# A change to a kernel

A Trainium2 kernel in Tile. Each change is traced through the code before it is run; then its result is given, and at the end why.

## The inputs

From the reference program:

~~~python
kernel_name = 'mk_cond_resid_d1_seqx_r4_d36b50'
def setup_inputs(seed: int=0):
    np.random.seed(seed)
    _w = jnp.asarray
    def _rec_inputs():
        import jax
        import jax.numpy as jnp
        _rk = jax.random.key(seed)
        x = -0.0005207 + 1.001 * jax.random.normal(jax.random.fold_in(_rk, 1), (8, 512, 256), jnp.float32)
        _lenS = 512 - jax.random.randint(jax.random.fold_in(_rk, 7), (8,), 0, max(1, 512 // 4) + 1, jnp.int32)
        _lenS2 = 512 - jax.random.randint(jax.random.fold_in(_rk, 8), (8,), 0, max(1, 512 // 4) + 1, jnp.int32)
        fside_Bx8_0 = jax.random.uniform(jax.random.fold_in(_rk, 11), (8, 8), jnp.float32, 0.0, 0.556406)
        condB_sharedgateprob = jax.random.uniform(jax.random.fold_in(_rk, 12), (8,), jnp.float32, 0.0, 0.794948)
        return (x, fside_Bx8_0, condB_sharedgateprob)
    x, fside_Bx8_0, condB_sharedgateprob = _rec_inputs()
    def _L0_cond_setup():
        import jax, jax.numpy as jnp
        import numpy as np
        E, B, S, D, F = (8, 2, 256, 256, 1024)
        key = jax.random.key(seed)
        ks = jax.random.split(key, 9)
        sc_d = 1.0 / np.sqrt(D)
        sc_f = 1.0 / np.sqrt(F)
        hidden_states = jax.random.normal(ks[0], (B, S, D), dtype=jnp.float32)
        gating_probs = jax.nn.softmax(jax.random.normal(ks[1], (B, E), dtype=jnp.float32), axis=-1)
        shared_gate_prob = jax.nn.sigmoid(jax.random.normal(ks[2], (B, 1), dtype=jnp.float32))
        Wg = jax.random.normal(ks[3], (E, D, F), dtype=jnp.float32) * sc_d
        Wu = jax.random.normal(ks[4], (E, D, F), dtype=jnp.float32) * sc_d
        Wd = jax.random.normal(ks[5], (E, F, D), dtype=jnp.float32) * sc_f
        Sg = jax.random.normal(ks[6], (D, F), dtype=jnp.float32) * sc_d
        Su = jax.random.normal(ks[7], (D, F), dtype=jnp.float32) * sc_d
        Sd = jax.random.normal(ks[8], (F, D), dtype=jnp.float32) * sc_f
        return {'hidden_states': hidden_states, 'gating_probs': gating_probs, 'shared_gate_prob': shared_gate_prob, 'Wg': Wg, 'Wu': Wu, 'Wd': Wd, 'Sg': Sg, 'Su': Su, 'Sd': Sd}
    _L0_cond_all = _L0_cond_setup()
    _L0_cond_in = {k: v for k, v in _L0_cond_all.items() if k in ('Wg', 'Wu', 'Wd', 'Sg', 'Su', 'Sd')}
    del _L0_cond_all
    return {'x': x, 'fside_Bx8_0': fside_Bx8_0, 'condB_sharedgateprob': condB_sharedgateprob, 'L0_cond_Wg': _L0_cond_in['Wg'], 'L0_cond_Wu': _L0_cond_in['Wu'], 'L0_cond_Wd': _L0_cond_in['Wd'], 'L0_cond_Sg': _L0_cond_in['Sg'], 'L0_cond_Su': _L0_cond_in['Su'], 'L0_cond_Sd': _L0_cond_in['Sd']}
~~~

## The kernel

This version passes the check below.

~~~python
from contextlib import ExitStack
import concourse.bass as bass
import concourse.tile as tile
from concourse import mybir
from concourse.bass import ts
from concourse.masks import make_identity
from concourse._compat import with_exitstack
F32 = mybir.dt.float32
AF = mybir.ActivationFunctionType
ALU = mybir.AluOpType
PSUM = bass.MemoryType.PSUM
@with_exitstack
def kernel_body(
    ctx: ExitStack,
    tc: tile.TileContext,
    x: bass.AP,
    gates: bass.AP,
    shared_gate: bass.AP,
    Wg: bass.AP,
    Wu: bass.AP,
    Wd: bass.AP,
    Sg: bass.AP,
    Su: bass.AP,
    Sd: bass.AP,
    out: bass.AP,
):
    nc = tc.nc
    B, S, D = x.shape
    E, _, F = Wg.shape
    P = 128
    HS = S // 2
    NT = S // P
    NE = E + 1
    NR = 4
    NH = B // NR
    C8 = (0.0, 0.5, -0.5, 1.0, -1.0, 2.0, -2.0, 4.0)
    CD = (0.0, 1.0, -1.0, 2.0)
    const = ctx.enter_context(tc.tile_pool(name="const", bufs=1))
    wpool = ctx.enter_context(tc.tile_pool(name="w", bufs=5))
    upool = ctx.enter_context(tc.tile_pool(name="u", bufs=4))
    fpool = ctx.enter_context(tc.tile_pool(name="wf", bufs=4))
    xpool = ctx.enter_context(tc.tile_pool(name="x4", bufs=4))
    vpool = ctx.enter_context(tc.tile_pool(name="v", bufs=3))
    pdpool = ctx.enter_context(tc.tile_pool(name="pd", bufs=4))
    hpool = ctx.enter_context(tc.tile_pool(name="h", bufs=5))
    sumpool = ctx.enter_context(tc.tile_pool(name="sum", bufs=9))
    tpool = ctx.enter_context(tc.tile_pool(name="t", bufs=1))
    apool = ctx.enter_context(tc.tile_pool(name="ap", bufs=1))
    vspool = ctx.enter_context(tc.tile_pool(name="vs", bufs=5))
    spool = ctx.enter_context(tc.tile_pool(name="s", bufs=3))
    dpool = ctx.enter_context(tc.tile_pool(name="d", bufs=5))
    udpool = ctx.enter_context(tc.tile_pool(name="ud", bufs=2))
    iopool = ctx.enter_context(tc.tile_pool(name="io", bufs=2))
    dram = ctx.enter_context(
        tc.tile_pool(name="dram", bufs=1, space=bass.MemoryType.DRAM)
    )
    ps_g = ctx.enter_context(tc.tile_pool(name="ps_g", bufs=3, space=PSUM))
    ps_o = ctx.enter_context(tc.tile_pool(name="ps_o", bufs=1, space=PSUM))
    ps_s = ctx.enter_context(tc.tile_pool(name="ps_s", bufs=1, space=PSUM))
    ident = const.tile([P, P], F32, name="ident")
    make_identity(nc, ident)
    gp = nc.gpsimd
    ve = nc.vector
    paced = [False]
    def behind_in_order(ins, name):
        tc.add_manual_dep(
            ins.ins, name,
            mybir.DependencyInfo(
                mybir.DependencyClass.NoSync, mybir.DependencyReason.DATA
            ),
        )
    def transfer(to, at):
        ins = nc.sync.dma_start(to, at)
        if paced[0]:
            traced = reversed(nc.cur_bb.bb.instructions)
            product = next(i for i in traced if i.engine == mybir.EngineType.PE)
            behind_in_order(ins, product.name)
    def mm(to, w, b, start):
        nc.tensor.matmul(to, w, b, start=start, stop=True, skip_group_check=True)
    def weights(e):
        return (Wg[e], Wu[e], Wd[e]) if e < E else (Sg, Su, Sd)
    coef = const.tile([P, NE, B], F32, name="coef")
    gt = const.tile([P, B, E], F32, name="gt")
    sgt = const.tile([P, B], F32, name="sgt")
    def load_gates():
        nc.scalar.dma_start(
            gt.rearrange("p b e -> p (b e)"),
            gates.rearrange("b e -> (b e)").partition_broadcast(P),
        )
        nc.scalar.dma_start(sgt, shared_gate.partition_broadcast(P))
    def make_coef():
        rest = const.tile([P, B], F32, name="rest")
        gp.tensor_scalar(rest, sgt, -1.0, 1.0, ALU.mult, ALU.add)
        for e in range(E):
            gp.tensor_tensor(coef[:, e, :], gt[:, :, e], rest, ALU.mult)
        gp.tensor_copy(coef[:, E, :], sgt)
    def new_po(name):
        return ps_o.tile([P, S], F32, tag="po", name=name)
    def new_stage(name):
        return ps_s.tile([P, S], F32, tag="st", name=name)
    def new_g(m, name):
        return ps_g.tile([P, S], F32, tag=f"g{m}", name=name)
    def touch_banks():
        banks = [
            pool.tile([P, S], F32, tag=tag, name=f"touch{tag}{k}")
            for pool, tag, n in (
                (ps_g, "g0", 3), (ps_g, "g1", 3), (ps_o, "po", 1), (ps_s, "st", 1)
            )
            for k in range(n)
        ]
        zero = spool.tile([P, 2 * S], mybir.dt.bfloat16, tag="sg", name="zero")[:, :S]
        ve.memset(zero, 0.0)
        warm = const.tile([P, 1], F32, name="warm")
        nc.scalar.activation(warm, ident[:, 0:1], AF.Silu)
        for bank in banks:
            nc.tensor.matmul(bank, zero[:, 0:P], zero, start=True, stop=True)
    hub_dram, form_dram = {}, {}
    hub = {}
    def dram_tile(name, shape):
        return dram.tile(shape, F32, tag=name, name=name)
    def first_rows(rows):
        for b in range(NR):
            pool = xpool if b < 2 else iopool
            xv = hub[b] = pool.tile(
                [P, 2, S], F32, tag="x4" if b < 2 else "io", name=f"xv{b}_0"
            )
            for k in (1, 0):
                pt = (new_po if k else new_stage)(f"ptx{b}_{k}")
                at = pt.rearrange("d (l t h) -> d t h l", l=4, h=32)
                for t in range(NT):
                    nc.tensor.transpose(at[:, t], rows[b][:, t, ts(k, P)], ident)
                if k == 1:
                    nc.scalar.copy(xv[:, 1], pt)
                    continue
                for s in range(2):
                    c = C8[2 * b + s]
                    if c == 0.0:
                        ve.tensor_copy(xv[:, 0, ts(s, HS)], pt[:, ts(s, HS)])
                    else:
                        ve.scalar_tensor_tensor(
                            xv[:, 0, ts(s, HS)], xv[:, 1, ts(s, HS)], -c,
                            pt[:, ts(s, HS)], ALU.mult, ALU.add,
                        )
            to = hub_dram[0, b] = dram_tile(f"xd0_{b}", [P, 2, S])
            transfer(to, xv)
            yield
    class Unit:
        pass
    units = []
    for h in range(NH):
        for e in range(NE):
            u = Unit()
            u.n, u.h, u.e = len(units), h, e
            u.opens, u.closes = e == 0, e == NE - 1
            u.name = f"{h}_{e}"
            u.WR, u.WD, u.Pt, u.Dt, u.rows, u.cols, u.HB, u.X = ({} for _ in range(8))
            u.UD, u.V, u.S = {}, {}, {}
            units.append(u)
    def half(t, s):
        return t[:, ts(s, HS)]
    def load_weights(u, b):
        t = u.WR[b] = wpool.tile([P, 2, 2, 2, P], F32, tag="w", name=f"w{u.name}_{b}")
        for m in range(2):
            transfer(
                t[:, m].rearrange("p k j f -> p k (j f)"),
                weights(u.e)[m][:, ts(b, 2 * P)].rearrange("(k p) f -> p k f", p=P),
            )
    def make_at(u, b):
        t = u.WR[b]
        first = 1 if C8[2 * b] == 0.0 else 0
        st = new_stage(f"at{u.name}_{b}").rearrange("p (m j f) -> p m j f", m=2, j=2)
        for j in range(first, 2):
            nc.scalar.mul(st[:, :, j], t[:, :, 0, j], C8[2 * b + j])
        ve.tensor_tensor(
            t[:, :, 1, first:], st[:, :, first:], t[:, :, 1, first:], ALU.add
        )
    def load_d(u, b):
        t = u.WD[b] = dpool.tile([P, 2, D], F32, tag="wd", name=f"wd{u.name}_{b}")
        transfer(
            t,
            weights(u.e)[2][2 * b * P : (2 * b + 2) * P].rearrange("(c p) d -> p c d", p=P),
        )
        if CD[b] != 0.0:
            ve.scalar_tensor_tensor(
                t[:, :, P:], t[:, :, :P], CD[b], t[:, :, P:], ALU.mult, ALU.add
            )
    def form_d(u, b, b2):
        made = u.UD[b, b2] = udpool.tile(
            [P, 2, 3, P], F32, tag="ud", name=f"ud{u.name}_{b}{b2}"
        )
        U = made[:, :, 0]
        gp.tensor_tensor(U, u.WD[b][:, :, P:], u.WD[b2][:, :, P:], ALU.subtract)
        d = CD[b] - CD[b2]
        if d != 1.0:
            gp.tensor_scalar(U, U, 1.0 / d, 0.0, ALU.mult, ALU.add)
        for r, row in enumerate((b, b2)):
            gp.tensor_tensor(made[:, :, 1 + r], U, u.WD[row][:, :, :P], ALU.subtract)
    accs = [{} for _ in range(NH)]
    def tile_of(h, key):
        accs[h][key] = apool.tile(
            [P, S], F32, tag=f"acc{key[0]}{key[1]}", name=f"acc{key[0]}{key[1]}_{h}"
        )
        return accs[h][key]
    def put(h, key, bank, s):
        acc = accs[h]
        if key not in acc:
            if s == 1.0:
                nc.scalar.copy(tile_of(h, key), bank)
            else:
                nc.scalar.mul(tile_of(h, key), bank, s)
        elif s == 1.0:
            ve.tensor_add(acc[key], bank, acc[key])
        elif s == -1.0:
            ve.tensor_sub(acc[key], acc[key], bank)
        else:
            ve.scalar_tensor_tensor(acc[key], bank, s, acc[key], ALU.mult, ALU.add)
    class Task:
        def __init__(self, u, kind, b, b2=None, k=None):
            self.u, self.kind, self.b, self.b2, self.k = u, kind, b, b2, k
            self.name = f"{kind}{b}{'' if b2 is None else b2}{'' if k is None else k}_{u.name}"
            self.bank, self.other = {}, {}
            if kind == "C":
                self.i, self.js = 2 * b + k, (2 * b2, 2 * b2 + 1)
                self.key = b, b2, k
            elif kind == "S":
                self.i, self.js = 2 * b, (2 * b + 1,)
                self.key = b, b, 0
            self.w = P * len(self.js) if kind != "H" else 0
        def load(self):
            u = self.u
            if self.kind == "H":
                if u.n:
                    t = self.xv = xpool.tile([P, 2, S], F32, tag="x4", name=f"xv{self.name}")
                    transfer(t, hub_dram[u.h, self.b])
                else:
                    self.xv = hub[self.b]
                return
            n = len(self.js)
            self.v = vpool.tile([P, n, HS], F32, tag="v", name=f"v{self.name}")
            self.vb = xpool.tile([P, 2, n, HS], F32, tag="x4", name=f"vb{self.name}")
            if (u.h, self.key) in form_dram:
                at = form_dram[u.h, self.key]
                transfer(self.v, at[:, 0])
                transfer(self.vb, at[:, 1:3])
                return
            xi, xj = hub[self.b], hub[self.js[0] // 2]
            si = self.i % 2
            vi, Bi = half(xi[:, 0], si), half(xi[:, 1], si)
            if n == 2:
                ve.tensor_tensor(
                    self.v, vi.unsqueeze(1).to_broadcast([P, 2, HS]),
                    xj[:, 0].rearrange("p (j s) -> p j s", j=2), ALU.subtract,
                )
            else:
                ve.tensor_tensor(self.v[:, 0], vi, half(xj[:, 0], 1), ALU.subtract)
            for q, j in enumerate(self.js):
                d = C8[self.i] - C8[j]
                ve.scalar_tensor_tensor(
                    self.vb[:, 0, q], half(xj[:, 1], j % 2), d, self.v[:, q],
                    ALU.mult, ALU.add,
                )
                ve.scalar_tensor_tensor(
                    self.vb[:, 1, q], Bi, -d, self.v[:, q], ALU.mult, ALU.subtract
                )
            at = form_dram[u.h, self.key] = dram_tile(
                f"xf{u.h}_{''.join(map(str, self.key))}", [P, 3, n, HS]
            )
            transfer(at[:, 0], self.v)
            transfer(at[:, 1:3], self.vb)
        def form_u(self):
            u, n = self.u, len(self.js)
            at_i = u.WR[self.b][:, :, 1, self.i % 2]
            t = self.U = upool.tile([P, 2, n, P], F32, tag="u", name=f"u{self.name}")
            st = new_stage(f"su{self.name}").rearrange("p (q m f) -> p m q f", m=2, q=2)
            for q, j in enumerate(self.js):
                d = C8[self.i] - C8[j]
                if d == 1.0:
                    nc.scalar.copy(st[:, :, q], at_i)
                else:
                    nc.scalar.mul(st[:, :, q], at_i, 1.0 / d)
            for q, j in enumerate(self.js):
                d = C8[self.i] - C8[j]
                at_j = u.WR[j // 2][:, :, 1, j % 2]
                ve.scalar_tensor_tensor(
                    t[:, :, q], at_j, -1.0 / d, st[:, :, q], ALU.mult, ALU.add
                )
        def form_w(self, r):
            u, n = self.u, len(self.js)
            if n == 1:
                if r == 0:
                    t = self.Ws = fpool.tile([P, 2, 2, P], F32, tag="wf", name=f"w{self.name}")
                    gp.tensor_tensor(
                        t, self.U.to_broadcast([P, 2, 2, P]),
                        u.WR[self.b][:, :, 0], ALU.subtract,
                    )
                    self.W = t[:, :, 0:1], t[:, :, 1:2]
                return
            if r == 0:
                self.W = []
            t = fpool.tile([P, 2, 2, P], F32, tag="wf", name=f"w{self.name}_{r}")
            a_i = u.WR[self.b][:, :, 0, self.i % 2].unsqueeze(2).to_broadcast([P, 2, 2, P])
            gp.tensor_tensor(
                t, self.U, a_i if r == 0 else u.WR[self.b2][:, :, 0], ALU.subtract
            )
            self.W.append(t)
        def seed(self, m):
            if self.kind == "H":
                return
            u = self.u
            if self.kind == "S":
                if m == 0:
                    return
                bank = self.bank[0] = new_g(1, f"b{self.name}")
                p = u.Pt[self.b]
                bank = bank.rearrange("p (m s) -> p m s", m=2)
                nc.scalar.copy(bank, p[:, :, HS:])
                ve.tensor_sub(bank, bank, p[:, :, :HS])
                return
            bank = self.bank[m] = new_g(m, f"b{self.name}_{m}")
            nc.scalar.copy(bank, u.Pt[self.b2][:, m])
            pi = u.Pt[self.b][:, m, ts(self.k, HS)]
            bank = bank.rearrange("p (j s) -> p j s", j=2)
            ve.tensor_sub(bank, bank, pi.unsqueeze(1).to_broadcast([P, 2, HS]))
        def stage1(self, m):
            u = self.u
            if self.kind == "H":
                t, xv = u.WR[self.b], self.xv
                bank = self.bank[m] = new_g(m, f"b{self.name}_{m}")
                for j in range(2):
                    mm(half(bank, j), t[:, m, 0, j], half(xv[:, 0], j), j == 0)
                if m == 0:
                    u.Pt[self.b] = pdpool.tile([P, 2, S], F32, tag="P", name=f"P{self.name}")
                    u.Dt[self.b] = pdpool.tile([P, 2, S], F32, tag="D", name=f"D{self.name}")
                nc.scalar.copy(u.Pt[self.b][:, m], bank)
            elif self.kind == "S":
                if m:
                    return
                bank = self.bank[0]
                for n in range(2):
                    mm(half(bank, n), self.U[:, n, 0], self.v[:, 0], False)
            else:
                bank = self.bank[m]
                for q in range(2):
                    mm(half(bank, q), self.U[:, m, q], self.v[:, q], False)
        def take(self, m):
            if self.kind == "C":
                other = self.other[m] = new_g(m, f"o{self.name}_{m}")
                ve.tensor_sub(other, self.u.Dt[self.b2][:, m], self.bank[m])
            elif self.kind == "S" and m:
                bank, other = self.bank[0], self.other[0]
                ve.tensor_sub(
                    other.rearrange("p (m s) -> p m s", m=2),
                    self.u.Dt[self.b][:, :, HS:],
                    bank.rearrange("p (m s) -> p m s", m=2),
                )
        def silu(self, bank):
            s = spool.tile([P, S], F32, tag="sg", name=f"sg{self.name}_{nc.next_id() if False else len(sgs)}")
            sgs.append(0)
            nc.scalar.activation(s, bank, AF.Silu)
            return s
        def feature(self, to, s, row, bank):
            b = NR * self.u.h + row
            ve.scalar_tensor_tensor(
                to, s, coef[:, self.u.e, b : b + 1], bank, ALU.mult, ALU.mult
            )
        def stage2(self, m, r):
            u, b, b2 = self.u, self.b, self.b2
            if self.kind == "H":
                if r:
                    return
                t, xv, bank = u.WR[b], self.xv, self.bank[m]
                for j in range(2):
                    mm(half(bank, j), t[:, m, 1, j], half(xv[:, 1], j), False)
                if m == 0:
                    self.sg = self.silu(bank)
                else:
                    R = u.rows[b] = sumpool.tile([P, 2, S], F32, tag="sum", name=f"r{b}_{u.name}")
                    diag = R.rearrange("p e (h s) -> p (e h) s", h=2)[:, 0:4:3]
                    self.feature(
                        diag, self.sg.rearrange("p (h s) -> p h s", h=2), b,
                        bank.rearrange("p (h s) -> p h s", h=2),
                    )
                nc.scalar.copy(u.Dt[b][:, m], bank)
            elif self.kind == "S":
                if m == 0:
                    return
                bank = self.other[0] if r == 0 else self.bank[0]
                for n in range(2):
                    mm(half(bank, n), self.W[r][:, n, 0], self.vb[:, r, 0], False)
                if r == 1:
                    as2 = bank.rearrange("p (m s) -> p m s", m=2)
                    ve.tensor_add(as2, as2, u.Dt[b][:, :, :HS])
                s = spool.tile([P, S], F32, tag="sg", name=f"sg{self.name}_{r}")[:, :HS]
                nc.scalar.activation(s, half(bank, 0), AF.Silu)
                R = u.rows[b]
                self.feature(half(R[:, r], 1 - r), s, b, half(bank, 1))
            else:
                bank = self.other[m] if r == 0 else self.bank[m]
                for q in range(2):
                    mm(half(bank, q), self.W[r][:, m, q], self.vb[:, r, q], False)
                if r == 1:
                    as2 = bank.rearrange("p (j s) -> p j s", j=2)
                    ve.tensor_add(
                        as2, as2,
                        u.Dt[b][:, m, ts(self.k, HS)].unsqueeze(1).to_broadcast([P, 2, HS]),
                    )
                if m == 0:
                    s = spool.tile([P, S], F32, tag="sg", name=f"sg{self.name}_{r}")
                    nc.scalar.activation(s, bank, AF.Silu)
                    self.other["s", r] = s
                    return
                s = self.other["s", r]
                for key in ((b, b2), (b2, b)):
                    if key not in u.HB:
                        u.HB[key] = hpool.tile(
                            [P, 2, S], F32, tag="h", name=f"h{key[0]}{key[1]}_{u.name}"
                        )
                if r == 0:
                    self.feature(u.HB[b, b2][:, self.k], s, b2, bank)
                else:
                    self.feature(
                        u.HB[b2, b][:, :, ts(self.k, HS)],
                        s.rearrange("p (j s) -> p j s", j=2), b,
                        bank.rearrange("p (j s) -> p j s", j=2),
                    )
        def finish(self):
            u, b, b2 = self.u, self.b, self.b2
            if self.kind != "C" or self.k == 0:
                return
            t = u.X[b, b2] = tpool.tile([P, 2, S], F32, tag="t", name=f"X{b}{b2}_{u.name}")
            for q in range(2):
                st = new_stage(f"sx{b}{b2}{q}_{u.name}")
                nc.scalar.copy(st, u.HB[b2, b][:, q])
                ve.tensor_sub(t[:, q], st, u.HB[b, b2][:, q])
            for what in (("c", b2, (b, b2)), ("c", b, (b2, b)), ("r", b, (b, b2)), ("r", b2, (b2, b))):
                sums.append((u, *what))
    sgs = []
    sums = []
    def add_sum():
        u, which, n, at = sums.pop(0)
        if which == "r":
            gp.tensor_tensor(u.rows[n], u.rows[n], u.HB[at], ALU.add)
            return
        first = n not in u.cols
        if first:
            u.cols[n] = sumpool.tile([P, 2, S], F32, tag="sum", name=f"c{n}_{u.name}")
        gp.tensor_tensor(
            u.cols[n], u.rows[n] if first else u.cols[n], u.HB[at], ALU.add
        )
    def flush_sums(u, n):
        while any(w is u and k == n for w, _, k, _ in sums):
            add_sum()
    kept = {}
    def keep(u, key):
        kept[u.h, key] = dram_tile(f"kept{u.h}{key[0]}{key[1]}", [P, S])
        transfer(kept[u.h, key], accs[u.h][key])
    def carried_dram(u, name, b, b2):
        key = u.h, (name, b, b2)
        if key not in kept:
            kept[key] = dram_tile(f"k{u.h}{name}{b}{b2}", [P, S])
        return kept[key]
    def load_carried(u, name, b, b2):
        t = u.V[name, b, b2] = vspool.tile(
            [P, S], F32, tag="vs", name=f"{name}{b}{b2}_{u.name}"
        )
        if not u.opens:
            transfer(t, carried_dram(u, name, b, b2))
    late = []
    def close_late():
        while late:
            V, b, b2 = late.pop(0)
            acc = accs[-1]
            gp.tensor_tensor(acc["b", b2], acc["b", b2], V, ALU.subtract)
            gp.tensor_tensor(acc["b", b], acc["b", b], V, ALU.add)
    def last(u):
        return u.closes and u.h + 1 == NH
    def pair(u, b, b2):
        d = CD[b] - CD[b2]
        bank = {}
        def fill(name):
            bank[name] = new_po(f"{name}{b}{b2}_{u.name}")
            if not u.opens:
                nc.scalar.copy(bank[name], u.V[name, b, b2])
        def products(name, form, at):
            o, t = bank[name], u.V[name, b, b2]
            for n in range(2):
                mm(o, u.UD[b, b2][:, n, form], at()[:, n], u.opens and n == 0)
            if not last(u):
                nc.scalar.copy(t, o)
                transfer(carried_dram(u, name, b, b2), t)
            elif name == "R":
                put(u.h, ("B", b2), o, d)
                nc.scalar.copy(t, o)
            elif name == "S":
                put(u.h, ("B", b), o, -d)
                ve.tensor_sub(u.V["R", b, b2], u.V["R", b, b2], o)
            else:
                ve.tensor_add(u.V["R", b, b2], o, u.V["R", b, b2])
                late.append((u.V["R", b, b2], b, b2))
        groups = (
            ("R", 1, lambda: u.HB[b, b2]), ("S", 2, lambda: u.HB[b2, b]),
            ("T", 0, lambda: u.X[b, b2]),
        )
        return [
            (lambda n=n: fill(n), lambda n=n, f=f, at=at: products(n, f, at))
            for n, f, at in groups
        ]
    def row_sums(u, b):
        key, acc, bank = ("b", b), accs[u.h], {}
        def fill():
            close_late()
            flush_sums(u, b)
            bank["p"] = new_po(f"p{b}_{u.name}")
            bank["full"] = key in acc
            if bank["full"]:
                nc.scalar.copy(bank["p"], acc[key])
        def first():
            po, full = bank["p"], bank["full"]
            for n in range(2):
                mm(po, u.WD[b][:, n, :P], u.rows[b][:, n], not full and n == 0)
            nc.scalar.copy(acc[key] if full else tile_of(u.h, key), po)
            if u.closes and not last(u):
                keep(u, key)
        def second():
            po, full = bank["q"], bank["fullB"]
            for n in range(2):
                mm(po, u.WD[b][:, n, P:], u.cols[b][:, n], not full and n == 0)
            key = "B", b
            nc.scalar.copy(acc[key] if full else tile_of(u.h, key), po)
            if u.closes and not last(u):
                keep(u, ("B", b))
        def fill_q():
            key = "B", b
            bank["q"] = new_po(f"q{b}_{u.name}")
            bank["fullB"] = key in acc
            if key in acc:
                nc.scalar.copy(bank["q"], acc[key])
        return [(fill, first), (fill_q, second)]
    def squares(a, b, q):
        return a[b].rearrange("s (k q d) -> q s k d", k=2, d=32)[q]
    def load_turned(to, b):
        at = x[b].rearrange("(c r t) d -> r t c d", r=32, t=NT)
        for k in (1, 0):
            for q in range(4):
                yield transfer(
                    to[:, k].rearrange("p (t c d) -> p t c d", t=NT, d=32)[ts(q, 32)],
                    at[:, :, :, ts(4 * k + q, 32)],
                )
    def io_tile(name):
        return iopool.tile([P, 2, S], F32, tag="io", name=name)
    def prepare(h):
        for b in range(NR):
            to = hub_dram[h, b] = dram_tile(f"xd{h}_{b}", [P, 2, S])
            rows, both = io_tile(f"xin{b}_{h}"), io_tile(f"xt{b}_{h}")
            yield from load_turned(rows, NR * h + b)
            yield
            yield
            for k in (1, 0):
                ve.transpose(both[:, k], rows[:, k])
                yield
            for s in range(2):
                c = C8[2 * b + s]
                if c != 0.0:
                    ve.scalar_tensor_tensor(
                        both[:, 0, ts(s, HS)], both[:, 1, ts(s, HS)], -c,
                        both[:, 0, ts(s, HS)], ALU.mult, ALU.add,
                    )
                yield
            transfer(to, both)
            yield
        for b in range(NR):
            t = io_tile(f"sf{b}_{h}")
            transfer(t, hub_dram[h, b])
            yield
            yield
            d = C8[2 * b] - C8[2 * b + 1]
            v = t[:, 0, 0:HS]
            gp.tensor_tensor(v, v, t[:, 0, HS:], ALU.subtract)
            nc.scalar.mul(t[:, 1, HS:], t[:, 1, HS:], d)
            nc.scalar.mul(t[:, 1, :HS], t[:, 1, :HS], -d)
            yield
            gp.tensor_tensor(t[:, 1, HS:], t[:, 1, HS:], v, ALU.add)
            gp.tensor_tensor(t[:, 1, :HS], t[:, 1, :HS], v, ALU.subtract)
            yield
            to = form_dram[h, (b, b, 0)] = dram_tile(f"xf{h}_{b}{b}0", [P, 3, 1, HS])
            for n, at in enumerate((v, t[:, 1, HS:], t[:, 1, :HS])):
                transfer(to[:, n, 0], at)
            yield
        for b, b2 in PAIRS:
            for k in range(2):
                i, js = 2 * b + k, (2 * b2, 2 * b2 + 1)
                ti, tj = io_tile(f"fi{b}{b2}{k}_{h}"), io_tile(f"fj{b}{b2}{k}_{h}")
                transfer(tj, hub_dram[h, b2])
                for n in range(2):
                    transfer(
                        ti[:, :, ts(n, HS)], hub_dram[h, b][:, :, ts(k, HS)]
                    )
                yield
                yield
                v = ti[:, 0]
                gp.tensor_tensor(v, v, tj[:, 0], ALU.subtract)
                for q, j in enumerate(js):
                    d = C8[i] - C8[j]
                    nc.scalar.mul(half(tj[:, 1], q), half(tj[:, 1], q), d)
                    nc.scalar.mul(half(ti[:, 1], q), half(ti[:, 1], q), -d)
                yield
                gp.tensor_tensor(tj[:, 1], tj[:, 1], v, ALU.add)
                yield
                gp.tensor_tensor(ti[:, 1], ti[:, 1], v, ALU.subtract)
                yield
                to = form_dram[h, (b, b2, k)] = dram_tile(f"xf{h}_{b}{b2}{k}", [P, 3, 2, HS])
                for n, at in enumerate((v, tj[:, 1], ti[:, 1])):
                    transfer(to[:, n], at.rearrange("p (j s) -> p j s", j=2))
                yield
    def close_rows(h):
        for i in range(NR):
            y = io_tile(f"y{i}_{h}")
            for r in range(2):
                transfer(y[:, r], kept[h, ("bB"[r], i)])
            yield
            for b, b2 in PAIRS:
                if i not in (b, b2):
                    continue
                s, d = 1.0 if i == b else -1.0, CD[b] - CD[b2]
                vs = io_tile(f"vs{i}_{b}{b2}_{h}")
                transfer(vs[:, 0], kept[h, ("T", b, b2)])
                transfer(vs[:, 1], kept[h, ("S", b, b2)])
                yield
                yield
                ve.tensor_sub(vs[:, 0], vs[:, 0], vs[:, 1])
                yield
                if i == b:
                    ve.scalar_tensor_tensor(
                        y[:, 1], vs[:, 1], -d, y[:, 1], ALU.mult, ALU.add
                    )
                    yield
                transfer(vs[:, 1], kept[h, ("R", b, b2)])
                yield
                yield
                ve.tensor_add(vs[:, 0], vs[:, 0], vs[:, 1])
                yield
                if i == b2:
                    ve.scalar_tensor_tensor(
                        y[:, 1], vs[:, 1], d, y[:, 1], ALU.mult, ALU.add
                    )
                    yield
                ve.scalar_tensor_tensor(y[:, 0], vs[:, 0], s, y[:, 0], ALU.mult, ALU.add)
                yield
            if CD[i] != 0.0:
                ve.scalar_tensor_tensor(
                    y[:, 1], y[:, 0], -CD[i], y[:, 1], ALU.mult, ALU.add
                )
                yield
            t = io_tile(f"to{i}_{h}")
            for r in range(2):
                ve.transpose(t[:, r], y[:, r])
                yield
            xr = y.rearrange("p a (c d) -> p (a c) d", d=32).rearrange(
                "p (c k) d -> p c k d", k=2
            )
            for q in range(4):
                transfer(xr[ts(q, 32)], squares(x, NR * h + i, q))
                yield
            yield
            for r in range(2):
                gp.tensor_tensor(
                    xr[:, :, r], t[:, r].rearrange("p (c d) -> p c d", d=32), xr[:, :, r],
                    ALU.add,
                )
                yield
            for q in range(4):
                transfer(squares(out, NR * h + i, q), xr[ts(q, 32)])
                yield
    def load_back(b):
        t = hpool.tile([P, NT, D], F32, tag="h", name=f"back{b}")
        transfer(t, x[NR * (NH - 1) + b].rearrange("(p t) d -> p t d", t=NT))
        return t
    def turn_back(b, back):
        acc = accs[-1]
        if CD[b] != 0.0:
            put(NH - 1, ("B", b), acc["b", b], -CD[b])
        for c in range(2):
            bank = new_g(c, f"row{b}_{c}")
            rows = bank.rearrange("p (t d) -> p t d", t=2)
            for n, (t, r) in enumerate(((0, 0), (1, 0), (0, 1), (1, 1))):
                nc.tensor.matmul(
                    rows[:, t, ts(r, P)], acc["bB"[r], b][:, ts(2 * c + t, P)], ident,
                    start=n == 0, stop=True, is_transpose=True, skip_group_check=True,
                )
            ve.tensor_add(back[:, 2 * c : 2 * c + 2], rows, back[:, 2 * c : 2 * c + 2])
            at = out[NR * (NH - 1) + b].rearrange("(p t) d -> p t d", t=NT)
            transfer(at[:, 2 * c : 2 * c + 2], back[:, 2 * c : 2 * c + 2])
        yield
    PAIRS = ((0, 1), (0, 2), (1, 2), (0, 3), (1, 3), (2, 3))
    def unit_tasks(u, nxt):
        for what in "01a H2 01b S2 02a 02b 12a H3 12b S3 03a 03b +H0 13a +S0 13b +H1 23a +S1 23b".split():
            at = u
            if what[0] == "+":
                at, what = nxt, what[1:]
                if at is None:
                    continue
            if what[0] in "HS":
                yield Task(at, what[0], int(what[1]))
            else:
                yield Task(at, "C", int(what[0]), int(what[1]), "ab".index(what[2]))
    tasks = [Task(units[0], k, b) for k, b in (("H", 0), ("H", 1), ("S", 0), ("S", 1))]
    for u in units:
        nxt = units[u.n + 1] if u.n + 1 < len(units) else None
        tasks += unit_tasks(u, nxt)
    place = {t.name: n for n, t in enumerate(tasks)}
    LOAD, FORM = 2, 2
    before, form_at = {}, {}
    def at_step(n, what):
        before.setdefault(max(n, 0), []).append(what)
    for n, t in enumerate(tasks):
        u = t.u
        if t.kind == "H":
            at_step(n - 6, lambda u=u, t=t: load_weights(u, t.b))
            at_step(n - 3, lambda u=u, t=t: make_at(u, t.b))
        at_step(n - LOAD, t.load)
        if t.kind != "H":
            form_at.setdefault(max(n - FORM, 0), []).append(t.form_u)
            at_step(n, lambda t=t: t.form_w(0))
            at_step(n, lambda t=t: t.form_w(1))
    DOWN = {
        4: "01", 5: "01", 6: "01", 8: "02", 9: "02", 10: "02 12", 11: "12", 12: "12",
        13: "03 03", 14: "03", 15: "r0 r0", 17: "13 13", 18: "13", 19: "r1", 20: "r1",
        21: "23", 22: "23 23", 23: "r2", 24: "r2", 27: "r3", 28: "r3",
    }
    FORM_D = {(0, 1): 2, (0, 2): 6, (1, 2): 8, (0, 3): 11, (1, 3): 15, (2, 3): 18}
    LOAD_D = (-5, -2, 2, 6)
    down_at = {}
    for u in units:
        base = place[f"C010_{u.name}"]
        streams = {}
        for what in ("r0", "r1", "r2", "r3", "01", "02", "12", "03", "13", "23"):
            streams[what] = (
                row_sums(u, int(what[1])) if what[0] == "r"
                else pair(u, int(what[0]), int(what[1]))
            )
        for n, groups in DOWN.items():
            for w in groups.split():
                down_at.setdefault(base + n, []).append(streams[w].pop(0))
                if w[0] != "r":
                    name = "TSR"[len(streams[w])]
                    at_step(
                        base + n - 2,
                        lambda u=u, name=name, w=w: load_carried(u, name, int(w[0]), int(w[1])),
                    )
        for (b, b2), n in FORM_D.items():
            at_step(base + n, lambda u=u, b=b, b2=b2: form_d(u, b, b2))
        for b, n in enumerate(LOAD_D):
            at_step(base + n, lambda u=u, b=b: load_d(u, b))
    HAND = {mybir.EngineType.PE, mybir.EngineType.Pool}
    by_hand = ExitStack()
    by_hand.enter_context(tc.manual_schedule(engines=HAND))
    touch_banks()
    load_gates()
    rows = []
    for b in range(NR):
        t = hpool.tile([P, NT, D], F32, tag="h", name=f"xin{b}")
        transfer(t, x[b].rearrange("(p t) d -> p t d", t=NT))
        rows.append(t)
    for _ in first_rows(rows):
        pass
    make_coef()
    aside = [prepare(1), close_rows(0)]
    for n in range(max(max(down_at), len(tasks)) + 1):
        nxt = tasks[n] if n < len(tasks) else None
        cur = tasks[n - 1] if 0 < n <= len(tasks) else None
        u = (cur or nxt or tasks[-1]).u
        for what in before.pop(n, ()):
            what()
        if n == 4:
            paced[0] = True
        ahead = tasks[n + 1] if n + 1 < len(tasks) else None
        groups = down_at.get(n, [])
        if len(groups) > 2:
            raise ValueError(n)
        if groups:
            groups[0][0]()
        for m in range(2):
            if nxt:
                nxt.stage1(m)
            def group():
                for _, products in groups[m : m + 1]:
                    products()
                    for fill, _ in groups[m + 1 :]:
                        fill()
            if cur and cur.kind == "S" and m:
                group()
            if cur:
                cur.stage2(m, 0)
            if not (cur and cur.kind == "S" and m):
                group()
            if m and nxt and nxt.kind == "S":
                nxt.other[0] = new_g(1, f"o{nxt.name}")
            if m and ahead:
                ahead.seed(1)
            if cur:
                cur.stage2(m, 1)
            if nxt:
                nxt.take(m)
            if ahead and m == 0:
                ahead.seed(0)
            if m == 0:
                for form in form_at.pop(n, ()):
                    form()
            if sums:
                add_sum()
            if u.n >= 1:
                side = aside[0] if u.h == 0 else aside[1] if u.n > NE else None
                if side is not None:
                    next(side, None)
        if cur:
            cur.finish()
        if u.closes and u.h + 1 < NH and cur and cur.name.startswith("C23"):
            for _ in aside[0]:
                pass
    for _ in aside[1]:
        pass
    close_late()
    backs = [load_back(b) for b in range(NR)]
    for b in range(NR):
        for _ in turn_back(b, backs[b]):
            pass
    by_hand.close()
_INS = [
    "x",
    "fside_Bx8_0",
    "condB_sharedgateprob",
    "L0_cond_Wg",
    "L0_cond_Wu",
    "L0_cond_Wd",
    "L0_cond_Sg",
    "L0_cond_Su",
    "L0_cond_Sd",
]
_OUTS = [((8, 512, 256), "float32")]
def kernel(**inputs):
    import numpy as _np
    import concourse.bacc as _bacc
    import concourse.tile as _tile
    from concourse import mybir as _mybir
    from concourse.bass_utils import run_bass_kernel_spmd as _run
    nc = _bacc.Bacc("TRN2", target_bir_lowering=False, num_devices=1)
    arrays, args = {}, []
    for name in _INS:
        a = _np.ascontiguousarray(inputs[name])
        arrays[f"in_{name}_dram"] = a
        args.append(nc.dram_tensor(f"in_{name}_dram", a.shape, _mybir.dt.from_np(a.dtype), kind="ExternalInput").ap())
    for i, (shape, dtype) in enumerate(_OUTS):
        dt = _mybir.dt.from_np(_np.dtype(dtype))
        args.append(nc.dram_tensor(f"out_{i}_dram", shape, dt, kind="ExternalOutput").ap())
    with _tile.TileContext(nc) as tc:
        kernel_body(tc, *args)
    r = _run(nc, [arrays], core_ids=[0])
    got = tuple(r.results[0][f"out_{i}_dram"] for i in range(len(_OUTS)))
    return got[0]
~~~

## The check

Each version is built for the chip and then run in the instruction-level simulator with its race detector on. The run must end, and the outputs must be finite and agree with the reference within bounds. A version can fail by a data race, a semaphore race, a deadlock, NaN or inf, wrong values, a read of memory that it has not written, or a refusal by the build. The simulator fills memory that was never written with NaN and refuses most reads of bytes that still belong to an earlier tile. Tile gives a tile its slot at its first write; tiles of one tag take their slots in the order in which the code first writes them, while other ready work may be reordered; a deadlock over slots is found when the kernel is built.

## Change 1, to the kernel above

~~~diff
--- before.py
+++ after.py
@@ -55,8 +55,7 @@
         tc.tile_pool(name="dram", bufs=1, space=bass.MemoryType.DRAM)
     )
     ps_g = ctx.enter_context(tc.tile_pool(name="ps_g", bufs=3, space=PSUM))
-    ps_o = ctx.enter_context(tc.tile_pool(name="ps_o", bufs=1, space=PSUM))
-    ps_s = ctx.enter_context(tc.tile_pool(name="ps_s", bufs=1, space=PSUM))
+    ps_o = ctx.enter_context(tc.tile_pool(name="ps_o", bufs=2, space=PSUM))
     ident = const.tile([P, P], F32, name="ident")
     make_identity(nc, ident)
     gp = nc.gpsimd
@@ -96,15 +95,14 @@
         gp.tensor_copy(coef[:, E, :], sgt)
     def new_po(name):
         return ps_o.tile([P, S], F32, tag="po", name=name)
-    def new_stage(name):
-        return ps_s.tile([P, S], F32, tag="st", name=name)
+    new_stage = new_po
     def new_g(m, name):
         return ps_g.tile([P, S], F32, tag=f"g{m}", name=name)
     def touch_banks():
         banks = [
             pool.tile([P, S], F32, tag=tag, name=f"touch{tag}{k}")
             for pool, tag, n in (
-                (ps_g, "g0", 3), (ps_g, "g1", 3), (ps_o, "po", 1), (ps_s, "st", 1)
+                (ps_g, "g0", 3), (ps_g, "g1", 3), (ps_o, "po", 2)
             )
             for k in range(n)
         ]
~~~

### Trace

1. The hunks, in diff order.
   - Pools: `ps_s` goes, and `ps_o` grows to `bufs=2`.
   - `new_stage = new_po`: staging tiles take tag "po", shape [128, 512] fp32, 2 KiB.
   - `touch_banks`: the ("po", 1) and ("st", 1) entries become ("po", 2). No index or semaphore is written by hand.

2. Space. Tags g0 and g1 hold three banks each and po holds two: 3 + 3 + 2 = 8 banks of 2 KiB. PSUM has 8 per partition, so it fits exactly. `ps_s` was used only in `new_stage` and `touch_banks`, and both are rewritten.

3. How many po-tag tiles are live at once? Staging tiles come from `first_rows`, `make_at`, `form_u` and `finish`, and each is written and last read inside its own call. An accumulator is written in `fill` (ACT copy) or by the first matmul when `u.opens`, and ends in `products`. The loop runs `groups[0][0]()`, then products at m=0, then `for fill, _ in groups[m + 1 :]`, then the second products at m=1. One accumulator plus one staging tile is the most.

4. Does fixed alternation of slots break this? Between the fill of group 0 and its products no staging tile is made: `stage1` and `stage2` make none. Between fill 1 and products 1 there is at most one `form_u` tile. `make_at` runs before the fills and `finish` after both products. A held accumulator is never lapped, under rotation or free choice.

5. Can the shared tag close a cycle with the hand-ordered PE? In unit 0, `fill` only calls `new_po`; the first write is the matmul, possibly after a `form_u` staging write. Slots follow first writes, so that order is the traced one. Data edges, slot releases, PE order and the `behind_in_order` edge (which picks an already traced PE instruction) all point backward in the trace. `close_late` and `flush_sums` inside `fill` are traced before its copy. No cycle forms.

6. Startup. For b=0, the k=1 transposes fill one tile, read by `nc.scalar.copy(xv[:, 1], pt)`; the k=0 transposes fill the other, read by DVE. Both reads precede the next b in the trace, so two slots suffice.

7. Written bits are the sharper question. Seeded accumulation (ACT copy, then matmul with start False) needs the bits set. `touch_banks` sets all 512 columns in both banks. The `first_rows` transposes write 128 strided columns each; if each starts its own group, the last leaves only a quarter of the columns set. The Trainium skill's PSUM page says a first_mm clears bits over the whole bank and that ACT writes never set them. Before, the staging bank never met a seeded matmul; now either bank can.

8. What restores them? In unit 0 `u.opens` gives start True on a full 512-column matmul, and `row_sums` does likewise because `key in acc` is false. That makes 18 pair products and 8 row-sum products. Seeded products begin with unit 1, at n = 28 (base 24 plus 4).

9. Do unit 0's products reach both banks? Base is 4.
   - n=8: `make_at` for H3 (staging), T01 (accumulator), `form_u` for task 10 (staging).
   - n=9: S01; task 11 is H, so no `form_u`; task 8 has k=0, so `finish` makes none.
   - n=10: R01 follows S01 directly.
   
   Adjacent tiles alternate under rotation, so S01 and R01 cover both banks. With free choice the slot depends on timing, but over 20 unit 0 accumulators interleave with staging tiles before n=28, so a bank missed by all is improbable. The allocator's choice is not printed.

10. Middle and last trips. Later staging uses write through ACT only and leave the bits set. Unit 9 opens with full start True writes again. Seeded fills cover the full tile, and start False adds to them. In `turn_back` the transposes use g banks, untouched here.

11. Partial staging reads. `make_at` with first=1 writes `st[:, :, 1]` and reads `st[:, :, first:]`. `form_u` for S writes and reads only q=0. No unwritten column is read after the slots are mixed.

12. Engines. The new neighbours in a bank are PE, ACT and DVE on successive tiles of one slot; the release of the earlier tile orders them. Pool reads no po tile: `form_w` takes `self.U` from SBUF. No bank collision follows.

13. Weighing: no certain fault appears. The riskiest access is a seeded product of unit 1 landing in a bank last touched by a `first_rows` transpose; `mm(o, ..., u.opens and n == 0)` in unit 0 closes it for both banks under rotation. A residual chance of wrong values remains with an unlucky slot choice. The forecast is a pass.

Verdict before the run: it passes the check (chance of passing: 85 in 100).

### Result

The version deadlocked.

~~~text
DeadlockException: Deadlock detected!
Tile vbC031_0_0_837 (needed by I-839, InstTensorScalarPtr from kernel.py::256) is waiting for a slot of tag 'x4' of pool 'x4' (bufs=4); all of that tag's slots are held by vbC030_0_0_783, vbS3_0_0_729, xv0_0_151, xv1_0_167.
Tile T02_0_0_905 (needed by I-908, InstMatmult from kernel.py::78) is waiting for a slot of tag 'po' of pool 'ps_o' (bufs=2); all of that tag's slots are held by sx120_0_0_889, sx121_0_0_892.
Tile bC031_0_0_1_932 (needed by I-933, InstTensorCopy from kernel.py::318) is waiting for a slot of tag 'g1' of pool 'ps_g' (bufs=3); all of that tag's slots are held by bC030_0_0_1_880, bS3_0_0_828, oS3_0_0_879.
Tile X12_0_0_888 (needed by I-891, InstTensorTensor from kernel.py::432) is waiting for a slot of tag 't' of pool 't' (bufs=1); all of that tag's slots are held by X02_0_0_721.
Tile wC031_0_0_1_946 (needed by I-947, InstTensorTensor from kernel.py::300) is waiting for a slot of tag 'wf' of pool 'wf' (bufs=4); all of that tag's slots are held by wC030_0_0_0_895, wC030_0_0_1_897, wC031_0_0_0_944, wS3_0_0_834.
If the tiles on a line above must be live at the same time, raise bufs= for their tag or give some of them another tag.
  line 853, in kernel: with _tile.TileContext(nc) as tc:
~~~

## Trying a fix

Tag t has one slot, held by X02 until the T02 products. C12b's `finish` runs at base+9, but T02 stands at base+10 (`10: "02 12"`). So X12's first write waits for a matmul traced later. Both sx120 and sx121 are read by the subtracts that write X12, so they keep both po slots, and T02 waits for one: a cycle. The x4, g1 and wf lines show later work stuck behind it. `new_stage = new_po` set it off, since T02 formerly had its own bank. The repair must trace T02's read before X12. A second t slot costs 4 KiB, and the pools already total about 207 of 208 KiB. Moving T02 into step 9 costs nothing; the other five pairs already have the previous T products before `finish`.

~~~diff
--- before.py
+++ after.py
@@ -722,5 +722,5 @@
             at_step(n, lambda t=t: t.form_w(1))
     DOWN = {
-        4: "01", 5: "01", 6: "01", 8: "02", 9: "02", 10: "02 12", 11: "12", 12: "12",
+        4: "01", 5: "01", 6: "01", 8: "02", 9: "02 02", 10: "12", 11: "12", 12: "12",
         13: "03 03", 14: "03", 15: "r0 r0", 17: "13 13", 18: "13", 19: "r1", 20: "r1",
         21: "23", 22: "23 23", 23: "r2", 24: "r2", 27: "r3", 28: "r3",
~~~

At base+9 the S02 products run at m=0 and T02's at m=1, both before `finish`, so every X tile's slot release is traced before its staging tiles. Two groups in a step is allowed. The vs tiles keep their order; T02's load moves one step earlier, within five slots. The remaining risk is a po bank whose written bits the start True products of unit 0 never restore, or a cycle not yet seen. Chance of passing: 83 in 100.

The patched version deadlocked.

~~~text
DeadlockException: Deadlock detected!
Tile X23_1_8_19762 (needed by I-19765, InstTensorTensor from kernel.py::432) is waiting for a slot of tag 't' of pool 't' (bufs=1); all of that tag's slots are held by X13_1_8_19678.
Tile R13_1_8_19769 (needed by I-19770, InstTensorCopy from kernel.py::481) is waiting for a slot of tag 'po' of pool 'ps_o' (bufs=2); all of that tag's slots are held by sx230_1_8_19763, sx231_1_8_19766.
If the tiles on a line above must be live at the same time, raise bufs= for their tag or give some of them another tag.
  line 853, in kernel: with _tile.TileContext(nc) as tc:
~~~

### A second try, on top of the first

The first fault is gone: no line names X12 or T02. The claim that the other five pairs were safe was wrong, as it counted steps only for units followed by another. The last unit, 1_8, has `nxt` None, so `unit_tasks` drops +H0, +S0, +H1 and +S1. C23b then falls on base+15 and its `finish` on base+16, while `DOWN` still puts the 13 products at base+17 and base+18. X23 therefore waits for X13, held until T13; sx230 and sx231 wait on X23 and hold both po slots, and R13 waits for one. The last `finish` must follow T13 at base+18 and precede T23 at base+22. Delaying that one call does this; moving the 13 products earlier would crowd r0 and the five vs slots.

~~~diff
--- before.py
+++ after.py
@@ -811,6 +811,8 @@
                 if side is not None:
                     next(side, None)
-        if cur:
+        if cur and n < len(tasks):
             cur.finish()
+        if n == len(tasks) + 2:
+            tasks[-1].finish()
         if u.closes and u.h + 1 < NH and cur and cur.name.startswith("C23"):
             for _ in aside[0]:
~~~

For unit 1_8, `len(tasks)` is base+16, so the delayed call runs at base+18 after T13. Its four sums are queued there, added by base+20, and r2 flushes at base+23. No h tile is allocated until `load_back`. The unit's other finishes, at base+3, 6, 9, 12 and 14, follow the previous T products. What weighs against it is the written bits of a po bank that unit 0 never reopens over all columns. Chance of passing: 85 in 100.

The patched version passed the check.

The run confirms that no slot cycle remains and that values agree in the simulator; the patched version was not run on a chip. The patch cures the fault and keeps the shared two-slot tag. It delays the last `finish` by two steps and moves T02's products up one. The hunk to `DOWN` alone deadlocked in the last unit; the hunk to `finish` was not tested without it. The tries' "must trace T02's read before X12" and "must follow T13" name orders that suffice while tag 't' has one slot and the shared tag has two, not the only ones. The step base+18 comes from `DOWN`, and the literal 2 in `len(tasks) + 2` has to move with it.

## Why change 1 failed

The rule that decides both runs is in the messages and in the check: a first write waits for a slot of its tag, and tiles of one tag are first written in traced order. With `tpool` at `bufs=1` and staging and accumulators sharing two slots, the previous pair's T accumulator therefore has to get its slot before the two staging tiles of the next `finish` can hold both. Tracing the T products before that `finish`, as the patch does, secures this.

Before the change staging held the one 'st' bank. T could take 'po', read its X tile and free it even when its products were traced after the next `finish`.

The second run adds a rule. `DOWN` counts fixed steps from a unit's base, while `finish` follows the place of a task. A unit without a successor has fewer tasks, so its last `finish` calls move up against the same products. An order that holds in the other units need not hold there.

On a chip. The build stops while the instructions are being ordered, so no program exists and nothing reaches a chip.

The trace in hindsight. Step 5 is the wrong one: "Data edges, slot releases, PE order and the `behind_in_order` edge ... all point backward in the trace." Slot releases were never checked for tag 't', where they point forward at two places. Steps 3 and 4 counted staging tiles as finished "inside its own call" and `finish` as harmless after both products. They did not ask what its DVE reader waits for. Comparing `tpool` `bufs=1` with `DOWN` and the places of the tasks would have shown it, if done for the last unit as well; step 10 passed over the tasks that this unit lacks.

Step 9 also reversed the streams. After `pop(0)`, "TSR"[2] is R, so n=8 is R01, n=9 S01 and n=10 T01. Its argument about adjacent tiles survives that.

The written-bits concern of steps 7 to 9 was not traced to an answer. The patched version still shares both 'po' banks between staging and seeded products, and it passed with correct values. The run does not print which slot each tile took.

To carry over. When two tags are merged into one pool, follow each tile's last reader to the slot that reader's own output needs, and look for a release that is traced later and itself needs a slot of the merged tag. Counting tiles live in trace order does not show such a cycle. Recount the order for the last trip, where missing tasks shift it against a fixed table.
